# A change to a kernel

A Trainium2 kernel in Tile for eight cores. Each change is traced through the code before it is run; then its result is given, and at the end why.

## The inputs

From the reference program:

~~~python
kernel_name = 'mk_conv_preact_d2_conv_nhwc768_c8d5a5'
~~~

The reference program's inputs, by name, type and shape, before any split over the cores:

~~~text
x: bfloat16 [4, 32, 32, 768]
L0_conv_Wq: bfloat16 [768, 768]
L0_conv_bq: bfloat16 [768]
L0_conv_Wk: bfloat16 [768, 768]
L0_conv_bk: bfloat16 [768]
L0_conv_Wv: bfloat16 [768, 768]
L0_conv_bv: bfloat16 [768]
L0_conv_Wp: bfloat16 [768, 768]
L0_conv_bp: bfloat16 [768]
L0_conv_rel_h: bfloat16 [63, 64]
L0_conv_rel_w: bfloat16 [63, 64]
L1_conv_qkv_w: bfloat16 [2304, 768]
L1_conv_out_w: bfloat16 [768, 768]
~~~

## The kernel

This version passes the check below. Parts that the changes do not touch are left out, as marked.

~~~python
from contextlib import ExitStack
import numpy as np
import ml_dtypes
import concourse.tile as tile
from concourse import bass, mybir
from concourse.libnrt import PhysicalAddress, get_dma_mask_from_physical, logical_to_physical_core_id
BF = mybir.dt.bfloat16
F32 = mybir.dt.float32
ALU = mybir.AluOpType
ACTF = mybir.ActivationFunctionType
ENG = mybir.EngineType
C = 768
NC = 6
HD = 64
OWN, HALO = 512, 96
MY = OWN + HALO
T = 1024
BIG = -30000.0
BIGD = 2.0 ** 60
def input_shard_spec():
    return {}
def _slot_rows(h):
    if h == 0:
        return list(range(32))
    return list(range(16, 32)) + [13, 14, 15] + list(range(0, 13))
# ... lines 26 to 56 left out
def kernel(tc, ins, outs):
# ... lines 58 to 68 left out
    avg_d = nc.inline_tensor(bf((half @ half.T).reshape(3, 128, 384).transpose(1, 0, 2)), "c_avg")
    ones_np = np.ones((128, 2, 64), np.float32)
    ones_np[96:, 1] = 0
    ones_d = nc.inline_tensor(bf(ones_np), "c_ones")
    gather = [nc.dram_tensor(f"gather_buf{i}", [8, n, C], BF) for i, n in enumerate((128, 128, 128, 64, 64))]
    pid = nc.partition_id(engines=[ENG.SP, ENG.Activation])
    h = pid % 2
    G = [list(range(8))]
    with ExitStack() as es:
        con = es.enter_context(tc.sbuf_pool(name="con", bufs=1))
        ident = con.tile([128, 128], BF, name="ident")
        ones = con.tile([128, 2, 64], BF, name="ones")
        avg = con.tile([128, 3, 384], BF, name="avg")
        bq_b = con.tile([128, 3], BF, name="bq_b")
        bk_b = con.tile([128, 3], BF, name="bk_b")
        bp_b = con.tile([128, 6], BF, name="bp_b")
        bvl = con.tile([128, 6], BF, name="bvl")
        bias_f = con.tile([128, 12], F32, name="bias_f")
        nhalf = con.tile([128, 3], F32, name="nhalf")
        flg = con.tile([128, 28], F32, name="flg")
        tiny = con.tile([128, 1], F32, name="tiny")
        zt = con.tile([128, 288], BF, name="zt")
        xT = con.tile([128, NC, T], BF, name="xT")
        wp = con.tile([128, NC, C], BF, name="wp")
        OT = con.tile([128, 3, T], BF, name="OT")
        OTr = [con.tile([128, MY], BF, name=f"OTr{p}") for p in range(3)]
        wtall = con.tile([128, 8, 6, 384], BF, name="wtall")
        st_mine = [con.tile([128, 3, 2], F32, name=f"st_mine{i}") for i in range(2)]
        st_peer = [con.tile([128, 3, 2], F32, name=f"st_peer{i}") for i in range(2)]
        cc = es.enter_context(tc.collective(
            replica_groups=G, sems=14,
            shared_outs=[t[:] for t in OTr] + [wtall[:], st_peer[0][:], st_peer[1][:]] + [g[:, :, :] for g in gather]))
        S_W, S_O, S_ST, S_G = 0, 1, 4, 6
        def arm_info(arm, to):
            r = arm.logical % 8
            tp = logical_to_physical_core_id(arm.logical - r + to, arm.node_id_4)
            pa = PhysicalAddress.from_phys(tp)
            mask_ = get_dma_mask_from_physical(int(arm) % 128, tp)
            return dict(pid=pa.pnc, routing_id=pa.rid, dma_engine_mask=mask_), bin(mask_).count("1")
        ei = 0
        def evac(out_, in_, bias=None, scale=None, eng=None):
            nonlocal ei
            if eng is None:
                eng = "va"[ei % 2] if not (bias is not None and scale is not None) else "v"
                ei += 1
            if eng == "v":
                if bias is None and scale is None:
                    nc.vector.tensor_copy(out_, in_)
                elif scale is None:
                    nc.vector.tensor_scalar(out_, in_, bias, None, ALU.add)
                elif bias is None:
# ... lines 120 to 122 left out
            else:
# ... lines 124 to 128 left out
                else:
                    nc.scalar.activation(out_, in_, ACTF.Identity, bias=bias)
        def mm64(o, lhsT, rhs, start, stop, **kw):
            m = o.shape[0]
            for a in range(0, m, 64):
                b = min(a + 64, m)
                nc.tensor.matmul(o[a:b], lhsT=lhsT[:, a:b], rhs=rhs, start=start, stop=stop, **kw)
        def bank():
            return psm.tile([128, 512], F32, name="pa", tag="a")
        def bank2():
            return psm.tile([128, 2, 512], F32, name="pss", tag="s")
        def bank_o():
            return psm.tile([128, 512], F32, name="po", tag="o")
        keep = es.enter_context(ExitStack())
        sb0 = keep.enter_context(tc.sbuf_pool(name="sb0", bufs=1))
        QA = sb0.tile([128, 6, T], BF, name="QA")
        KA = sb0.tile([128, 6, T], BF, name="KA")
        VA = sb0.tile([128, 8, 384], BF, name="VA")
        sbp = keep.enter_context(tc.sbuf_pool(name="sbp", bufs=4))
        tr = keep.enter_context(ExitStack())
        sbx = tr.enter_context(tc.sbuf_pool(name="sbx", bufs=1))
        xn = sbx.tile([128, NC, T], BF, name="xn")
        wq = sbx.tile([128, NC, 384], BF, name="wq")
        wk = sbx.tile([128, NC, 384], BF, name="wk")
        wv = sbx.tile([128, NC, 384], BF, name="wv")
        wnat = sbx.tile([128, 3, C], BF, name="wnat")
        wts = sbx.tile([128, 6, 384], BF, name="wts")
        Rh = sbx.tile([128, 32, 32], BF, name="Rh")
        Rw = sbx.tile([128, 32, 32], BF, name="Rw")
        selh = sbx.tile([63, 1024], BF, name="selh")
        selw = sbx.tile([63, 1024], BF, name="selw")
        relh = sbx.tile([63, 2, 64], BF, name="relh")
        relw = sbx.tile([63, 2, 64], BF, name="relw")
        xnat = [sbx.tile([128, C], BF, name=f"xnat{t}") for t in range(8)]
        with tc.manual_schedule(engines={ENG.SP, ENG.Activation, ENG.Pool}):
            nc.scalar.dma_start(out=ident[:], in_=ident_d[:, :])
            starts = []
            for t in range(4):
                starts.append((t, 0, 128, pid * 512 + t * 128))
            inb = lambda v, hi: nc.s_assert_within(v, 0, hi, skip_runtime_bounds_check_because="the core index is 0..7")
            starts.append((4, 0, 96, inb(pid * 512 + 512 - h * 608, 4000)))
            rest = inb(pid * 512 + 608 - h * 1120, 3680)
# ... lines 171 to 173 left out
            for i, (t, p0, n, st) in enumerate(starts):
                eng = nc.sync if i % 2 == 0 else nc.scalar
                eng.dma_start(out=xnat[t][p0:p0 + n, :], in_=xf[bass.ds(st, n), :])
            nc.scalar.preload_act_table_set("natural_log_exp_and_others")
            for i in range(2):
                nc.gpsimd.dma_start(out=relw[:, i, :], in_=ins["L0_conv_rel_w"][:, :])
                nc.gpsimd.dma_start(out=relh[:, i, :], in_=ins["L0_conv_rel_h"][:, :])
            nc.gpsimd.dma_start(out=selw[:], in_=selw_d[:, :])
            nc.gpsimd.dma_start(out=avg[:], in_=avg_d[:, :, :])
            nc.gpsimd.dma_start(out=ones[:], in_=ones_d[:, :, :])
            nc.sync.dma_start(out=selh[:], in_=selh_d[bass.ds(h, 1), :, :].rearrange("o p f -> (o p) f"))
            wsl = lambda n: ins[n][:, bass.ds(h * 384, 384)].rearrange("(c p) f -> p c f", p=128)
            nc.sync.dma_start(out=wq[:], in_=wsl("L0_conv_Wq"))
            for arm in tc.SwitchCoreId([ENG.SP], n=128):
                r = arm.logical % 8
                if r < 6:
                    srcw = ins["L1_conv_qkv_w"][r * 384:(r + 1) * 384, :]
                else:
                    srcw = ins["L1_conv_out_w"][(r - 6) * 384:(r - 5) * 384, :]
                nc.sync.dma_start(out=wnat[:], in_=srcw.rearrange("(b p) d -> p b d", p=128))
            nc.sync.dma_start(out=wk[:], in_=wsl("L0_conv_Wk"))
            nc.sync.dma_start(out=wv[:], in_=wsl("L0_conv_Wv"))
            for par in range(2):
                o = KA[:].rearrange("p (a b) t -> p a b t", b=2)[64 * (1 - par):64 * (1 - par) + 64, :, par, :]
                for a in range(3):
                    nc.sync.dma_start(out=o[:, a, :], in_=oh_d[:, :])
            wpr = ins["L0_conv_Wp"]
            nc.sync.dma_start(out=wp[:, 0:3, :], in_=wpr[bass.ds(h * 384, 384), :].rearrange("(c p) f -> p c f", p=128))
            nc.sync.dma_start(out=wp[:, 3:6, :], in_=wpr[bass.ds(384 - h * 384, 384), :].rearrange("(c p) f -> p c f", p=128))
            with nc.allow_non_contiguous_dma("small bias loads"):
                vec = lambda n, o, l: ins[n][bass.ds(o, l)].rearrange("(c p) -> p c", p=128)
                nc.scalar.dma_start(out=bq_b[:], in_=vec("L0_conv_bq", h * 384, 384))
                nc.scalar.dma_start(out=bk_b[:], in_=vec("L0_conv_bk", h * 384, 384))
                nc.sync.dma_start(out=bvl[:, 0:3], in_=vec("L0_conv_bv", h * 384, 384))
                nc.sync.dma_start(out=bvl[:, 3:6], in_=vec("L0_conv_bv", 384 - h * 384, 384))
                nc.gpsimd.dma_start(out=bp_b[:], in_=ins["L0_conv_bp"].rearrange("(c p) -> p c", p=128))
        nc.gpsimd.memset(nhalf[:], -0.5)
        nc.gpsimd.memset(flg[:], 0.0)
        nc.gpsimd.memset(zt[:], 0.0)
        nc.gpsimd.memset(tiny[:], 1.0 / BIGD)
        class Norm:
            def __init__(self, pool, name):
                self.mv = pool.tile([128, 6, 2], F32, name=f"mv{name}")
                self.sq = pool.tile([128, 6], F32, name=f"sq{name}")
                self.hl = pool.tile([128, 2, 6, 2], BF, name=f"hl{name}")
                self.g = [pool.tile([128, 3, 2], F32, name=f"g{name}{i}") for i in range(2)]
                self.t = [pool.tile([128, 3], F32, name=f"t{name}{i}") for i in range(2)]
                self.r = [pool.tile([128, 3], F32, name=f"r{name}{i}") for i in range(2)]
                self.nb = [pool.tile([128, 3], F32, name=f"nb{name}{i}") for i in range(2)]
            def sums(self, hf, ps, shift=None):
                cs = slice(3 * hf, 3 * hf + 3)
                mv, hl = self.mv, self.hl
                if shift is not None:
                    nc.vector.tensor_add(mv[:, cs, 0], mv[:, cs, 0], shift)
                nc.vector.tensor_mul(self.sq[:, cs], mv[:, cs, 0], mv[:, cs, 0])
                nc.vector.tensor_add(mv[:, cs, 1], mv[:, cs, 1], self.sq[:, cs])
                nc.vector.tensor_copy(hl[:, 0, cs, :], mv[:, cs, :])
                nc.vector.tensor_sub(hl[:, 1, cs, :], mv[:, cs, :], hl[:, 0, cs, :])
                for co in range(3):
                    near = [(k, ci) for k in range(2) for ci in range(3) if abs(ci - co) < 2]
                    for k, ci in near:
                        mm64(ps[:, co, :], avg[:, ci, co * 128:(co + 1) * 128], hl[:, k, 3 * hf + ci, :], (k, ci) == near[0], (k, ci) == near[-1], skip_group_check=True)
            def rstd_a(self, hf):
                g, t = self.g[hf], self.t[hf]
                nc.vector.tensor_mul(t[:], g[:, :, 0], g[:, :, 0])
                nc.vector.scalar_tensor_tensor(t[:], g[:, :, 1], 1e-5, t[:], ALU.add, ALU.subtract)
                nc.gpsimd.tensor_tensor(self.r[hf][:], t[:], nhalf[:], ALU.pow)
            def rstd_b(self, hf):
                nc.vector.scalar_tensor_tensor(self.nb[hf][:], self.g[hf][:, :, 0], -1.0, self.r[hf][:], ALU.mult, ALU.mult)
            def scale(self, c):
                return self.r[c // 3][:, c % 3:c % 3 + 1], self.nb[c // 3][:, c % 3:c % 3 + 1]
        n0 = Norm(con, "n0")
        bn0 = con.tile([128, 6, 2, 6], F32, name="bn0")
        ms = es.enter_context(ExitStack())
        ps0 = ms.enter_context(tc.psum_pool(name="ps0", bufs=1))
        ms.enter_context(tc.manual_schedule(engines={ENG.PE, ENG.DVE, ENG.Activation}))
        xps = [[ps0.tile([128, 2, 512], BF, name=f"xps{hf}{j}") for j in range(3)] for hf in range(2)]
        def x_half(hf):
            for t in range(4):
                for c in range(NC):
                    nc.tensor.transpose(xps[hf][c // 2][:, c % 2, t * 128:(t + 1) * 128], xnat[4 * hf + t][:, c * 128:(c + 1) * 128], ident[:])
        def x_stats(hf, j):
            for c in (2 * j, 2 * j + 1):
                nc.vector.bn_stats(bn0[:, c, hf, :], xps[hf][j][:, c % 2, :])
            nc.scalar.copy(xT[:, 2 * j:2 * j + 2, hf * 512:hf * 512 + 512], xps[hf][j][:])
        def aggr(c):
            nc.vector.bn_aggr(n0.mv[:, c, :], bn0[:, c, :, :])
        def x_norm(c, eng):
            sc, sh = n0.scale(c)
            if eng == "a":
                nc.scalar.activation(xn[:, c, :], xT[:, c, :], ACTF.Identity, bias=sh, scale=sc)
            else:
                nc.vector.tensor_scalar(xn[:, c, :], xT[:, c, :], sc, sh, ALU.mult, ALU.add)
        x_half(0)
        for j in range(3):
            x_stats(0, j)
        x_half(1)
        for j in range(2):
            x_stats(1, j)
        for c in range(3):
            aggr(c)
        gps = [ps0.tile([128, 3, 2], F32, name=f"gps{hf}") for hf in range(2)]
        n0.sums(0, gps[0])
        for c in (4, 5):
            nc.vector.bn_stats(bn0[:, c, 1, :], xps[1][2][:, c % 2, :])
        nc.vector.tensor_scalar(n0.g[0][:], gps[0][:], 1.0 / 24, None, ALU.mult)
        n0.rstd_a(0)
        for c in range(3, 6):
            aggr(c)
        n0.sums(1, gps[1])
        nc.scalar.copy(xT[:, 4:6, 512:1024], xps[1][2][:])
        n0.rstd_b(0)
        x_norm(0, "v")
        x_norm(1, "a")
        nc.vector.tensor_scalar(n0.g[1][:], gps[1][:], 1.0 / 24, None, ALU.mult)
        n0.rstd_a(1)
        x_norm(2, "v")
        n0.rstd_b(1)
        x_norm(3, "v")
        x_norm(4, "a")
        x_norm(5, "v")
        nc.vector.tensor_copy(bias_f[:, 0:3], bq_b[:])
        nc.vector.tensor_copy(bias_f[:, 3:6], bk_b[:])
        ms.close()
        psx = es.enter_context(ExitStack())
        psm = psx.enter_context(tc.psum_pool(name="psm", bufs=2, reuse_waits="tile"))
        def gather_weights():
            for c in range(NC):
                ps = psm.tile([128, 384], BF, name="pswt", tag="o")
                for b in range(3):
                    nc.tensor.transpose(ps[:, b * 128:(b + 1) * 128], wnat[:, b, c * 128:(c + 1) * 128], ident[:])
                evac(wts[:, c, :], ps[:])
            return cc.remote_dma_broadcast_einops(
                wtall[:].rearrange("p r c f -> p r (c f)"), wts[:].rearrange("p c f -> p (c f)"),
                remote_sem=cc.sems[S_W], repeat="R p f -> S p R f")
        late = [None]
        def qk_half(w, p, i, dst, bias0, scale, ps=None):
            if ps is None:
                ps = bank()[:]
            for c in range(NC):
                mm64(ps, w[:, c, p * 128:(p + 1) * 128], xn[:, c, i * 512:(i + 1) * 512], c == 0, c == NC - 1)
            for par in range(2):
                pr = slice(64 * par, 64 * par + 64)
                evac(dst[pr, 2 * p + par, i * 512:(i + 1) * 512], ps[pr, :], bias_f[pr, bias0 + p:bias0 + p + 1], scale, late[0])
        def v_tile(t):
            ps = bank()
            for c in range(NC):
                mm64(ps[:, 0:384], xn[:, c, t * 128:(t + 1) * 128], wv[:, c, :], c == 0, c == NC - 1)
            evac(VA[:, t, :], ps[:, 0:384])
        def rel_bias(p, i, ps=None):
            if ps is None:
                ps = bank()[:]
# ... lines 326 to 348 left out
        inc_w = gather_weights()
        def inverse(pd, dst, fcol):
            nc.vector.tensor_scalar(dst, pd, BIGD, None, ALU.min, ALU.max, accum_out=flg[:, 2 * fcol:2 * fcol + 1])
            nc.scalar.activation(dst, dst, ACTF.Ln, bias=tiny[:])
            nc.scalar.activation(dst, dst, ACTF.Exp, scale=-1.0, accum_out=flg[:, 2 * fcol + 1:2 * fcol + 2])
        def bias_p():
            bps = psm.tile([128, 6], F32, name="psbp", tag="a")
            for m in range(NC):
                for c in range(NC):
                    nc.tensor.matmul(bps[:, m:m + 1], lhsT=wp[:, c, m * 128:(m + 1) * 128], rhs=bvl[:, c:c + 1], start=c == 0, stop=c == NC - 1)
            nc.vector.tensor_add(bias_f[:, 6:12], bps[:], bp_b[:])
        L1 = {}
        def open_l1():
            tr.close()
            sb1 = keep.enter_context(tc.sbuf_pool(name="sb1", bufs=1, reuse_waits="tile"))
            QA1 = L1["QA1"] = sb1.tile([128, 12, OWN], BF, name="QA1")
            KA1 = L1["KA1"] = sb1.tile([128, 12, 640], BF, name="KA1")
            VA1 = L1["VA1"] = sb1.tile([128, 5, 768], BF, name="VA1")
            L1["x1"] = sb1.tile([128, NC, MY], BF, name="x1")
            L1["x1n"] = sb1.tile([128, NC, 640], BF, name="x1n")
# ... lines 369 to 383 left out
        def l0_scores(u):
            p, i, kt = units[u]
            ps = bank2()
            for par in range(2):
                hd = 2 * p + par
                mm64(ps[:, par, :], KA[:, hd, kt * 128:(kt + 1) * 128], QA[:, hd, i * 512:(i + 1) * 512], True, True)
            pt = sbp.tile([128, 2, 512], BF, name="pt")
            nc.scalar.activation(pt[:], ps[:], ACTF.Exp)
            state[u] = pt
        def l0_av(u):
            p, i, kt = units[u]
            pt = state.pop(u)
            if kt == 0:
                state["po"] = bank_o()
                state["acc"] = sbp.tile([128, 2, 512], BF, name="acc", bufs=2)
                state["p0"] = pt
            po, acc = state["po"], state["acc"]
            for par in range(2):
                hd = 2 * p + par
                nc.tensor.matmul(po[64 * par:64 * par + 64, :], lhsT=VA[:, kt, hd * 64:hd * 64 + 64], rhs=pt[:, par, :], start=kt == 0, stop=kt == 7, skip_group_check=True)
            if kt == 1:
                nc.vector.tensor_add(acc[:], state["p0"][:], pt[:])
            elif kt > 1:
                nc.vector.tensor_add(acc[:], acc[:], pt[:])
            if kt == 7:
                return lambda: l0_norm(p, i, po, acc)
        def l0_norm(p, i, po, acc):
            pd = bank()
            for par in range(2):
                nc.tensor.matmul(pd[64 * par:64 * par + 64, :], lhsT=ones[:, 0, :], rhs=acc[:, par, :], start=True, stop=True)
            rec = sbp.tile([128, 512], F32, name="rec", bufs=2)
            inverse(pd[:], rec[:], 2 * p + i)
            nc.vector.tensor_mul(OT[:, p, i * 512:(i + 1) * 512], po[:], rec[:])
            for arm in tc.SwitchCoreId([ENG.Pool], n=128):
                r = arm.logical % 8
                to, n = arm_info(arm, r ^ 1)
                if i:
                    sends = [(512, 512, 0)] if r % 2 == 0 else [(608, 416, 0), (512, 96, 416)]
                else:
                    sends = [(416, 96, 512)] if r % 2 == 0 else [(0, 96, 512)]
                for a, ln, d in sends:
                    cc.remote_dma(OTr[p][:, d:d + ln], OT[:, p, a:a + ln], remote_sem=cc.sems[S_O + p], **to)
                if i == 0:
                    cc.wait_inc(cc.sems[S_O + p], n * (3 if r % 2 == 0 else 2), acquire=[OTr[p][:]])
        pend = {}
        nu = len(units)
        for u in range(nu):
# ... lines 431 to 435 left out
            if u in pend:
                pend.pop(u)()
            late[0] = "v" if u >= 16 else None
            if u in fill:
                fill[u]()
        x1, x1n, QA1, KA1, VA1 = (L1[k] for k in ("x1", "x1n", "QA1", "KA1", "VA1"))
        cc.wait_inc(cc.sems[S_W], inc_w, acquire=[wtall[:]])
        pa, ph = [None] * 6, [None] * 6
        early = (0, 3, 1, 4)
        def main_only(ms):
            for m in ms:
                mm64(pa[m], ident[:], xT[:, m, 0:OWN], True, False, skip_group_check=True)
                for c in early:
                    src = OT[:, c, 0:OWN] if c < 3 else OTr[c - 3][:, 0:OWN]
                    mm64(pa[m], wp[:, c, m * 128:(m + 1) * 128], src, False, False, skip_group_check=True)
        def halo_only(ms, bank_):
            mm64(bank_, zt[:, 0:128], zt[:], True, False, skip_group_check=True)
            for m in ms:
                mm64(ph[m], ident[:], xT[:, m, OWN:MY], False, False, skip_group_check=True)
                for c in early:
                    src = OT[:, c, OWN:MY] if c < 3 else OTr[c - 3][:, OWN:MY]
                    mm64(ph[m], wp[:, c, m * 128:(m + 1) * 128], src, False, False, skip_group_check=True)
        ms = es.enter_context(ExitStack())
        l0_av(nu - 2)
        t2 = bank2()
        pa[0], pa[1] = t2[:, 0, :], t2[:, 1, :]
        main_only([0, 1])
        nx = l0_av(nu - 1)
        t2 = bank2()
        pa[2], pa[3] = t2[:, 0, :], t2[:, 1, :]
        main_only([2, 3])
        nx()
        for m in (4, 5):
            pa[m] = bank()[:]
            main_only([m])
        for k in range(2):
            t1 = bank_o()[:, 0:3 * HALO].rearrange("p (m t) -> p m t", m=3)
            for m in range(3):
                ph[3 * k + m] = t1[:, m, :]
            halo_only(range(3 * k, 3 * k + 3), t1.rearrange("p m t -> p (m t)"))
        ms.enter_context(tc.manual_schedule(engines={ENG.PE, ENG.DVE, ENG.Activation}))
        n1 = Norm(con, "n1")
        bn1 = con.tile([128, 6, 6], F32, name="bn1")
        def exchange(hf):
            for arm in tc.SwitchCoreId([ENG.Pool], n=128):
                r = arm.logical % 8
                to, n = arm_info(arm, r ^ 1)
                cc.remote_dma(st_peer[hf][:], st_mine[hf][:], remote_sem=cc.sems[S_ST + hf], **to)
                cc.wait_inc(cc.sems[S_ST + hf], n, acquire=[st_peer[hf][:]])
        def last_proj(*ms_):
            for m in ms_:
                for c in (2, 5):
                    src = OT[:, c, 0:OWN] if c < 3 else OTr[c - 3][:, 0:OWN]
                    mm64(pa[m], wp[:, c, m * 128:(m + 1) * 128], src, False, c == 5, skip_group_check=True)
            for m in ms_:
                nc.vector.bn_stats(bn1[:, m, :], pa[m])
                nc.scalar.activation(x1[:, m, 0:OWN], pa[m], ACTF.Identity, bias=bias_f[:, 6 + m:7 + m])
            for m in ms_:
                nc.vector.bn_aggr(n1.mv[:, m, :], bn1[:, m, :])
        def last_halo(m):
            for c in (2, 5):
                src = OT[:, c, OWN:MY] if c < 3 else OTr[c - 3][:, OWN:MY]
                mm64(ph[m], wp[:, c, m * 128:(m + 1) * 128], src, False, c == 5, skip_group_check=True)
        def halo_evac(m):
            nc.scalar.activation(x1[:, m, OWN:MY], ph[m], ACTF.Identity, bias=bias_f[:, 6 + m:7 + m])
        def send_sums(hf):
            ps = psm.tile([128, 3, 2], F32, name="gps", tag="s")
            n1.sums(hf, ps[:], bias_f[:, 6 + 3 * hf:9 + 3 * hf])
            nc.vector.tensor_scalar(st_mine[hf][:], ps[:], 0.5 / 24, None, ALU.mult)
            exchange(hf)
        def recv_sums(hf):
            nc.vector.tensor_add(n1.g[hf][:], st_mine[hf][:], st_peer[hf][:])
            n1.rstd_a(hf)
        def x1_norm(hf):
            for c in range(3 * hf, 3 * hf + 3):
                sc, sh = n1.scale(c)
                nc.vector.tensor_scalar(x1n[:, c, 0:MY], x1[:, c, :], sc, sh, ALU.mult, ALU.add)
        for m in range(3):
            last_halo(m)
        last_proj(0, 1)
        last_proj(2, 3)
        for m in range(3, 6):
            last_halo(m)
        send_sums(0)
        last_proj(4)
        last_proj(5)
        send_sums(1)
        for m in range(6):
            halo_evac(m)
        recv_sums(0)
        n1.rstd_b(0)
        x1_norm(0)
        recv_sums(1)
        sbq = keep.enter_context(tc.sbuf_pool(name="sbq", bufs=4))
        def wblk(b, c):
            return wtall[:, b // 3, c, (b % 3) * 128:(b % 3) * 128 + 128]
        jobs = []
        def job(m, n, lhsT, rhs, ev):
            def run(ps, cs):
                for c in cs:
                    mm64(ps[0:m, 0:n], lhsT(c), rhs(c), c == 0, c == NC - 1)
            jobs.append((run, ev))
        def q_job(p):
            def ev(ps):
                for par in range(2):
                    pr = slice(64 * par, 64 * par + 64)
                    evac(QA1[pr, 2 * p + par, :], ps[pr, 0:OWN])
            job(128, OWN, lambda c: wblk(p, c), lambda c: x1n[:, c, 0:OWN], ev)
        def k_job(p):
            def ev(ps):
                for par in range(2):
                    pr = slice(64 * par, 64 * par + 64)
                    evac(KA1[pr, 2 * p + par, 0:512], ps[pr, :], scale=0.125)
            job(128, 512, lambda c: wblk(6 + p, c), lambda c: x1n[:, c, 0:512], ev)
        def kh_job(p3):
            def run(ps, cs):
                for p in range(3):
                    for c in cs:
                        mm64(ps[:, p * 128:(p + 1) * 128], wblk(6 + 3 * p3 + p, c), x1n[:, c, 512:640], c == 0, c == NC - 1, skip_group_check=True)
            def ev(ps):
                for par in range(2):
                    pr = slice(64 * par, 64 * par + 64)
                    kk = KA1[:].rearrange("p (a b) t -> p a b t", b=2)[pr, 3 * p3:3 * p3 + 3, par, 512:640]
                    evac(kk, ps[pr, 0:384].rearrange("p (a t) -> p a t", a=3), scale=0.125)
            jobs.append((run, ev))
        def v_job(t, hf):
            def ev(ps):
                evac(VA1[:, t, hf * 384:hf * 384 + 384], ps[:, 0:384])
            job(128, 384, lambda c: x1n[:, c, t * 128:t * 128 + 128], lambda c: wtall[:, 4 + hf, c, :], ev)
# ... lines 565 to 572 left out
        psx.close()
        psb = psx.enter_context(tc.psum_pool(name="psb", bufs=8, reuse_waits="tile"))
        def bank8():
            return psb.tile([128, 512], F32, name="pb")
        first = [bank8()[:] for _ in range(6)]
        nf = len(first)
        for k, (ps, (run, ev)) in enumerate(zip(first, jobs)):
            run(ps, range(0, 3))
            if k == 1:
                n1.rstd_b(1)
                x1_norm(1)
        for ps, (run, ev) in zip(first, jobs):
            run(ps, range(3, 6))
            ev(ps)
        ms.close()
        for run, ev in jobs[nf:]:
            ps = bank8()[:]
            run(ps, range(6))
            ev(ps)
        psx.close()
        psm = psx.enter_context(tc.psum_pool(name="psm1", bufs=2, reuse_waits="tile"))
        O1 = x1n[:].rearrange("p c t -> p (c t)")[:, 0:NC * OWN].rearrange("p (c t) -> p c t", c=NC)
        def blocks_of(t):
            if t == 0:
                return [(0, 0, 128), (1, 0, 128), (4, 0, 96)]
            if t == 3:
                return [(3, 0, 128), (2, 0, 128), (4, 32, 96)]
            return [(t, 0, 128), (t + 1, 32, 96), (t - 1, 0, 96)]
        def l1_scores(u):
            t, p = u // 6, u % 6
            ps = bank2()
            o = 0
            for kb, q0, nq in blocks_of(t):
                for par in range(2):
                    hd = 2 * p + par
                    mm64(ps[:, par, o:o + nq], KA1[:, hd, kb * 128:kb * 128 + 128], QA1[:, hd, t * 128 + q0:t * 128 + q0 + nq], True, True)
                o += nq
            pt = sbq.tile([128, 2, 352], BF, name="pt1")
            nc.scalar.activation(pt[:, :, 0:o], ps[:, :, 0:o], ACTF.Exp)
            state[u] = pt
        def l1_av(u):
# ... lines 614 to 628 left out
            if p % 3 == 2:
                rec = sbp.tile([128, 512], F32, name="rec", bufs=2)
                inverse(state["pd"][:, 0:384], rec[:, 0:384], 6 + 2 * t + p // 3)
                nc.vector.tensor_mul(O1[:, p - 2:p + 1, t * 128:(t + 1) * 128], po, rec[:, 0:384].rearrange("p (a q) -> p a q", a=3))
        def send_out(ot, n, row, i):
            sem, buf = cc.sems[S_G + i], gather[i]
            for arm in tc.SwitchCoreId([ENG.Pool, ENG.SP, ENG.Activation], n=128):
                r = arm.logical % 8
                if r:
                    to, _ = arm_info(arm, 0)
                    cc.remote_dma(buf[r, :, :], ot, remote_sem=sem, **to)
                else:
                    base = arm.logical
                    me = int(arm) % 128
                    cnt = sum(bin(get_dma_mask_from_physical(logical_to_physical_core_id(base + q, arm.node_id_4), me)).count("1") for q in range(1, 8))
                    nc.scalar.dma_start(out=out[row:row + n, :], in_=ot)
                    cc.wait_inc(sem, cnt, acquire=[buf[:, :, :]])
                    nc.sync.dma_start(out=out.rearrange("(r a) c -> r a c", r=8)[1:8, row:row + n, :], in_=buf[1:8, :, :])
        def l1_out(t):
            ot = sbq.tile([128, C], BF, name="ot", bufs=3)
            pss = [bank(), bank()]
            for cs in (range(0, 3), range(3, 6)):
                for hf in range(2):
                    ps = pss[hf]
                    for c in cs:
                        mm64(ps[:, 0:384], O1[:, c, t * 128:(t + 1) * 128], wtall[:, 6 + hf, c, :], c == 0, c == 5, skip_group_check=True)
                    if cs[0] == 0:
                        for k in range(3):
                            mm64(ps[:, k * 128:(k + 1) * 128], x1[:, 3 * hf + k, t * 128:(t + 1) * 128], ident[:], False, False, skip_group_check=True)
            for hf in range(2):
                evac(ot[:, hf * 384:(hf + 1) * 384], pss[hf][:, 0:384], eng="va"[hf])
            send_out(ot[:], 128, t * 128, t)
        def l1_out_last(t):
# ... lines 662 to 673 left out
            for k in range(2):
                ot = sbq.tile([64, C], BF, name="otl", bufs=2)
# ... lines 676 to 688 left out
~~~

## The check

Each version is built for the chip and then run in the instruction-level simulator with its race detector on. The run must end, and the outputs must be finite and agree with the reference within bounds. A version can fail by a data race, a semaphore race, a deadlock, NaN or inf, wrong values, a read of memory that it has not written, or a refusal by the build. The simulator fills memory that was never written with NaN and refuses most reads of bytes that still belong to an earlier tile. Tile gives a tile its slot at its first write; tiles of one tag take their slots in the order in which the code first writes them, while other ready work may be reordered; a deadlock over slots is found when the kernel is built. The race detector takes semaphore waits and drains, with what follows from them, as order. Queue order serves between TensorE's matmuls and transposes, except in the row-tile case below; on another engine it does not order a compute instruction's write after an earlier compute instruction's read, whatever the distance. It also counts as data races, when nothing orders them, two engines on one PSUM bank and 32-partition quadrant, reads included; two matmuls from different row tiles of one tiling mode into one bank and quadrant; and two Pool instructions in which different Q7 cores both read or both write the same 16 partitions, the cores being counted from each operand's start partition. A wait on an engine's compute instruction covers its earlier compute instructions. Most reads of SBUF or PSUM bytes last written under another tensor's name are refused, padding included.

## Change 1, to the kernel above

~~~diff
--- before.py
+++ after.py
@@ -84,21 +84,22 @@
         bp_b = con.tile([128, 6], BF, name="bp_b")
         bvl = con.tile([128, 6], BF, name="bvl")
         bias_f = con.tile([128, 12], F32, name="bias_f")
-        nhalf = con.tile([128, 3], F32, name="nhalf")
+        eps = con.tile([128, 1], F32, name="eps")
         flg = con.tile([128, 28], F32, name="flg")
         tiny = con.tile([128, 1], F32, name="tiny")
         zt = con.tile([128, 288], BF, name="zt")
         xT = con.tile([128, NC, T], BF, name="xT")
         wp = con.tile([128, NC, C], BF, name="wp")
         OT = con.tile([128, 3, T], BF, name="OT")
-        OTr = [con.tile([128, MY], BF, name=f"OTr{p}") for p in range(3)]
+        OTr = [con.tile([128, OWN], BF, name=f"OTr{p}") for p in range(3)]
+        OTh = [con.tile([128, HALO], BF, name=f"OTh{p}") for p in range(3)]
         wtall = con.tile([128, 8, 6, 384], BF, name="wtall")
         st_mine = [con.tile([128, 3, 2], F32, name=f"st_mine{i}") for i in range(2)]
         st_peer = [con.tile([128, 3, 2], F32, name=f"st_peer{i}") for i in range(2)]
         cc = es.enter_context(tc.collective(
-            replica_groups=G, sems=14,
-            shared_outs=[t[:] for t in OTr] + [wtall[:], st_peer[0][:], st_peer[1][:]] + [g[:, :, :] for g in gather]))
-        S_W, S_O, S_ST, S_G = 0, 1, 4, 6
+            replica_groups=G, sems=15,
+            shared_outs=[t[:] for t in OTr + OTh] + [wtall[:], st_peer[0][:], st_peer[1][:]] + [g[:, :, :] for g in gather]))
+        S_W, S_O, S_ST, S_G, S_H = 0, 1, 4, 6, 11
         def arm_info(arm, to):
             r = arm.logical % 8
             tp = logical_to_physical_core_id(arm.logical - r + to, arm.node_id_4)
@@ -160,8 +161,10 @@
         relh = sbx.tile([63, 2, 64], BF, name="relh")
         relw = sbx.tile([63, 2, 64], BF, name="relw")
         xnat = [sbx.tile([128, C], BF, name=f"xnat{t}") for t in range(8)]
+        nc.gpsimd.memset(zt[:], 0.0)
         with tc.manual_schedule(engines={ENG.SP, ENG.Activation, ENG.Pool}):
             nc.scalar.dma_start(out=ident[:], in_=ident_d[:, :])
+            nc.gpsimd.dma_start(out=ones[:], in_=ones_d[:, :, :])
             starts = []
             for t in range(4):
                 starts.append((t, 0, 128, pid * 512 + t * 128))
@@ -180,7 +183,6 @@
                 nc.gpsimd.dma_start(out=relh[:, i, :], in_=ins["L0_conv_rel_h"][:, :])
             nc.gpsimd.dma_start(out=selw[:], in_=selw_d[:, :])
             nc.gpsimd.dma_start(out=avg[:], in_=avg_d[:, :, :])
-            nc.gpsimd.dma_start(out=ones[:], in_=ones_d[:, :, :])
             nc.sync.dma_start(out=selh[:], in_=selh_d[bass.ds(h, 1), :, :].rearrange("o p f -> (o p) f"))
             wsl = lambda n: ins[n][:, bass.ds(h * 384, 384)].rearrange("(c p) f -> p c f", p=128)
             nc.sync.dma_start(out=wq[:], in_=wsl("L0_conv_Wq"))
@@ -207,91 +209,70 @@
                 nc.sync.dma_start(out=bvl[:, 0:3], in_=vec("L0_conv_bv", h * 384, 384))
                 nc.sync.dma_start(out=bvl[:, 3:6], in_=vec("L0_conv_bv", 384 - h * 384, 384))
                 nc.gpsimd.dma_start(out=bp_b[:], in_=ins["L0_conv_bp"].rearrange("(c p) -> p c", p=128))
-        nc.gpsimd.memset(nhalf[:], -0.5)
+        nc.gpsimd.memset(eps[:], 1e-5)
         nc.gpsimd.memset(flg[:], 0.0)
-        nc.gpsimd.memset(zt[:], 0.0)
         nc.gpsimd.memset(tiny[:], 1.0 / BIGD)
         class Norm:
-            def __init__(self, pool, name):
-                self.mv = pool.tile([128, 6, 2], F32, name=f"mv{name}")
-                self.sq = pool.tile([128, 6], F32, name=f"sq{name}")
-                self.hl = pool.tile([128, 2, 6, 2], BF, name=f"hl{name}")
-                self.g = [pool.tile([128, 3, 2], F32, name=f"g{name}{i}") for i in range(2)]
-                self.t = [pool.tile([128, 3], F32, name=f"t{name}{i}") for i in range(2)]
-                self.r = [pool.tile([128, 3], F32, name=f"r{name}{i}") for i in range(2)]
-                self.nb = [pool.tile([128, 3], F32, name=f"nb{name}{i}") for i in range(2)]
-            def sums(self, hf, ps, shift=None):
-                cs = slice(3 * hf, 3 * hf + 3)
-                mv, hl = self.mv, self.hl
-                if shift is not None:
-                    nc.vector.tensor_add(mv[:, cs, 0], mv[:, cs, 0], shift)
-                nc.vector.tensor_mul(self.sq[:, cs], mv[:, cs, 0], mv[:, cs, 0])
-                nc.vector.tensor_add(mv[:, cs, 1], mv[:, cs, 1], self.sq[:, cs])
-                nc.vector.tensor_copy(hl[:, 0, cs, :], mv[:, cs, :])
-                nc.vector.tensor_sub(hl[:, 1, cs, :], mv[:, cs, :], hl[:, 0, cs, :])
-                for co in range(3):
-                    near = [(k, ci) for k in range(2) for ci in range(3) if abs(ci - co) < 2]
+            def __init__(self, name, n, c0):
+                self.n, self.c0 = n, c0
+                self.hl = con.tile([128, 2, n, 2], BF, name=f"hl{name}")
+                self.g = con.tile([128, n, 2], F32, name=f"g{name}")
+                self.t = con.tile([128, n], F32, name=f"t{name}")
+                self.r = con.tile([128, n], F32, name=f"r{name}")
+                self.nb = con.tile([128, n], F32, name=f"nb{name}")
+            def sums(self, ps, src):
+                hl = self.hl
+                nc.vector.tensor_copy(hl[:, 0], src)
+                nc.vector.tensor_sub(hl[:, 1], src, hl[:, 0])
+                for co in range(self.n):
+                    near = [(k, ci) for k in range(2) for ci in range(self.n) if ci // 3 == co // 3 and abs(ci - co) < 2]
                     for k, ci in near:
-                        mm64(ps[:, co, :], avg[:, ci, co * 128:(co + 1) * 128], hl[:, k, 3 * hf + ci, :], (k, ci) == near[0], (k, ci) == near[-1], skip_group_check=True)
-            def rstd_a(self, hf):
-                g, t = self.g[hf], self.t[hf]
+                        mm64(ps[:, co, :], avg[:, ci % 3, co % 3 * 128:(co % 3 + 1) * 128], hl[:, k, ci, :], (k, ci) == near[0], (k, ci) == near[-1], skip_group_check=True)
+            def rstd(self):
+                g, t, r = self.g, self.t, self.r
                 nc.vector.tensor_mul(t[:], g[:, :, 0], g[:, :, 0])
-                nc.vector.scalar_tensor_tensor(t[:], g[:, :, 1], 1e-5, t[:], ALU.add, ALU.subtract)
-                nc.gpsimd.tensor_tensor(self.r[hf][:], t[:], nhalf[:], ALU.pow)
-            def rstd_b(self, hf):
-                nc.vector.scalar_tensor_tensor(self.nb[hf][:], self.g[hf][:, :, 0], -1.0, self.r[hf][:], ALU.mult, ALU.mult)
+                nc.vector.tensor_sub(t[:], g[:, :, 1], t[:])
+                nc.scalar.activation(t[:], t[:], ACTF.Ln, bias=eps[:])
+                nc.scalar.activation(r[:], t[:], ACTF.Exp, scale=-0.5)
+                nc.vector.scalar_tensor_tensor(self.nb[:], g[:, :, 0], -1.0, r[:], ALU.mult, ALU.mult)
             def scale(self, c):
-                return self.r[c // 3][:, c % 3:c % 3 + 1], self.nb[c // 3][:, c % 3:c % 3 + 1]
-        n0 = Norm(con, "n0")
-        bn0 = con.tile([128, 6, 2, 6], F32, name="bn0")
+                k = c - self.c0
+                return self.r[:, k:k + 1], self.nb[:, k:k + 1]
+        n0 = Norm("n0", 6, 0)
         ms = es.enter_context(ExitStack())
         ps0 = ms.enter_context(tc.psum_pool(name="ps0", bufs=1))
+        sb_sq = ms.enter_context(tc.sbuf_pool(name="sbsq", bufs=8))
         ms.enter_context(tc.manual_schedule(engines={ENG.PE, ENG.DVE, ENG.Activation}))
         xps = [[ps0.tile([128, 2, 512], BF, name=f"xps{hf}{j}") for j in range(3)] for hf in range(2)]
-        def x_half(hf):
-            for t in range(4):
+        csum = ps0.tile([128, 6, 2], F32, name="csum")
+        nc.tensor.matmul(csum[:].rearrange("p c k -> p (c k)"), lhsT=zt[:, 0:128], rhs=zt[:, 0:12], start=True, stop=False, skip_group_check=True)
+        xsq = [sb_sq.tile([128, C], BF, name="xsq") for _ in range(8)]
+        def x_sums(t):
+            for c in range(NC):
+                cs = slice(c * 128, c * 128 + 128)
+                nc.tensor.matmul(csum[:, c, 0:1], lhsT=xnat[t][:, cs], rhs=ones[:, 0, 0:1], start=False, stop=t == 7, skip_group_check=True)
+                nc.tensor.matmul(csum[:, c, 1:2], lhsT=xsq[t][:, cs], rhs=ones[:, 0, 0:1], start=False, stop=t == 7, skip_group_check=True)
+        for t in range(8):
+            nc.vector.tensor_mul(xsq[t][:], xnat[t][:], xnat[t][:])
+        for hf in range(2):
+            for t in range(4 * hf, 4 * hf + 4):
                 for c in range(NC):
-                    nc.tensor.transpose(xps[hf][c // 2][:, c % 2, t * 128:(t + 1) * 128], xnat[4 * hf + t][:, c * 128:(c + 1) * 128], ident[:])
-        def x_stats(hf, j):
-            for c in (2 * j, 2 * j + 1):
-                nc.vector.bn_stats(bn0[:, c, hf, :], xps[hf][j][:, c % 2, :])
-            nc.scalar.copy(xT[:, 2 * j:2 * j + 2, hf * 512:hf * 512 + 512], xps[hf][j][:])
-        def aggr(c):
-            nc.vector.bn_aggr(n0.mv[:, c, :], bn0[:, c, :, :])
-        def x_norm(c, eng):
+                    nc.tensor.transpose(xps[hf][c // 2][:, c % 2, (t % 4) * 128:(t % 4 + 1) * 128], xnat[t][:, c * 128:(c + 1) * 128], ident[:])
+                if t:
+                    x_sums(t - 1)
+            for j in range(3):
+                nc.scalar.copy(xT[:, 2 * j:2 * j + 2, hf * 512:hf * 512 + 512], xps[hf][j][:])
+        x_sums(7)
+        gps = ps0.tile([128, 6, 2], F32, name="gps")
+        n0.sums(gps, csum[:])
+        nc.vector.tensor_scalar(n0.g[:], gps[:], 1.0 / (24 * T), None, ALU.mult)
+        n0.rstd()
+        for c in range(NC):
             sc, sh = n0.scale(c)
-            if eng == "a":
+            if c in (1, 4):
                 nc.scalar.activation(xn[:, c, :], xT[:, c, :], ACTF.Identity, bias=sh, scale=sc)
             else:
                 nc.vector.tensor_scalar(xn[:, c, :], xT[:, c, :], sc, sh, ALU.mult, ALU.add)
-        x_half(0)
-        for j in range(3):
-            x_stats(0, j)
-        x_half(1)
-        for j in range(2):
-            x_stats(1, j)
-        for c in range(3):
-            aggr(c)
-        gps = [ps0.tile([128, 3, 2], F32, name=f"gps{hf}") for hf in range(2)]
-        n0.sums(0, gps[0])
-        for c in (4, 5):
-            nc.vector.bn_stats(bn0[:, c, 1, :], xps[1][2][:, c % 2, :])
-        nc.vector.tensor_scalar(n0.g[0][:], gps[0][:], 1.0 / 24, None, ALU.mult)
-        n0.rstd_a(0)
-        for c in range(3, 6):
-            aggr(c)
-        n0.sums(1, gps[1])
-        nc.scalar.copy(xT[:, 4:6, 512:1024], xps[1][2][:])
-        n0.rstd_b(0)
-        x_norm(0, "v")
-        x_norm(1, "a")
-        nc.vector.tensor_scalar(n0.g[1][:], gps[1][:], 1.0 / 24, None, ALU.mult)
-        n0.rstd_a(1)
-        x_norm(2, "v")
-        n0.rstd_b(1)
-        x_norm(3, "v")
-        x_norm(4, "a")
-        x_norm(5, "v")
         nc.vector.tensor_copy(bias_f[:, 0:3], bq_b[:])
         nc.vector.tensor_copy(bias_f[:, 3:6], bk_b[:])
         ms.close()
@@ -420,11 +401,11 @@
                 if i:
                     sends = [(512, 512, 0)] if r % 2 == 0 else [(608, 416, 0), (512, 96, 416)]
                 else:
-                    sends = [(416, 96, 512)] if r % 2 == 0 else [(0, 96, 512)]
+                    sends = [(416, 96, 0)] if r % 2 == 0 else [(0, 96, 0)]
+                dst, sem = (OTr[p], cc.sems[S_O + p]) if i else (OTh[p], cc.sems[S_H + p])
                 for a, ln, d in sends:
-                    cc.remote_dma(OTr[p][:, d:d + ln], OT[:, p, a:a + ln], remote_sem=cc.sems[S_O + p], **to)
-                if i == 0:
-                    cc.wait_inc(cc.sems[S_O + p], n * (3 if r % 2 == 0 else 2), acquire=[OTr[p][:]])
+                    cc.remote_dma(dst[:, d:d + ln], OT[:, p, a:a + ln], remote_sem=sem, **to)
+                cc.wait_inc(sem, n * (2 if i and r % 2 == 0 else 1), acquire=[dst[:]])
         pend = {}
         nu = len(units)
         for u in range(nu):
@@ -441,7 +422,7 @@
         x1, x1n, QA1, KA1, VA1 = (L1[k] for k in ("x1", "x1n", "QA1", "KA1", "VA1"))
         cc.wait_inc(cc.sems[S_W], inc_w, acquire=[wtall[:]])
         pa, ph = [None] * 6, [None] * 6
-        early = (0, 3, 1, 4)
+        early = (0, 3, 1, 4, 5)
         def main_only(ms):
             for m in ms:
                 mm64(pa[m], ident[:], xT[:, m, 0:OWN], True, False, skip_group_check=True)
@@ -452,8 +433,8 @@
             mm64(bank_, zt[:, 0:128], zt[:], True, False, skip_group_check=True)
             for m in ms:
                 mm64(ph[m], ident[:], xT[:, m, OWN:MY], False, False, skip_group_check=True)
-                for c in early:
-                    src = OT[:, c, OWN:MY] if c < 3 else OTr[c - 3][:, OWN:MY]
+                for c in (0, 3, 1, 4):
+                    src = OT[:, c, OWN:MY] if c < 3 else OTh[c - 3][:]
                     mm64(ph[m], wp[:, c, m * 128:(m + 1) * 128], src, False, False, skip_group_check=True)
         ms = es.enter_context(ExitStack())
         l0_av(nu - 2)
@@ -474,58 +455,50 @@
                 ph[3 * k + m] = t1[:, m, :]
             halo_only(range(3 * k, 3 * k + 3), t1.rearrange("p m t -> p (m t)"))
         ms.enter_context(tc.manual_schedule(engines={ENG.PE, ENG.DVE, ENG.Activation}))
-        n1 = Norm(con, "n1")
+        n1 = [Norm(f"n1{hf}", 3, 3 * hf) for hf in range(2)]
         bn1 = con.tile([128, 6, 6], F32, name="bn1")
+        mv1 = con.tile([128, 6, 2], F32, name="mv1")
+        sq1 = con.tile([128, 6], F32, name="sq1")
         def exchange(hf):
             for arm in tc.SwitchCoreId([ENG.Pool], n=128):
                 r = arm.logical % 8
                 to, n = arm_info(arm, r ^ 1)
                 cc.remote_dma(st_peer[hf][:], st_mine[hf][:], remote_sem=cc.sems[S_ST + hf], **to)
                 cc.wait_inc(cc.sems[S_ST + hf], n, acquire=[st_peer[hf][:]])
-        def last_proj(*ms_):
-            for m in ms_:
-                for c in (2, 5):
-                    src = OT[:, c, 0:OWN] if c < 3 else OTr[c - 3][:, 0:OWN]
-                    mm64(pa[m], wp[:, c, m * 128:(m + 1) * 128], src, False, c == 5, skip_group_check=True)
+        def x1_evac(m):
+            nc.scalar.activation(x1[:, m, 0:OWN], pa[m], ACTF.Identity, bias=bias_f[:, 6 + m:7 + m])
+        for m in range(6):
+            mm64(pa[m], wp[:, 2, m * 128:(m + 1) * 128], OT[:, 2, 0:OWN], False, True, skip_group_check=True)
+        for m in range(6):
+            for c, src in ((2, OT[:, 2, OWN:MY]), (5, OTh[2][:])):
+                mm64(ph[m], wp[:, c, m * 128:(m + 1) * 128], src, False, c == 5, skip_group_check=True)
+        for hf in range(2):
+            ms_ = range(3 * hf, 3 * hf + 3)
+            cs = slice(3 * hf, 3 * hf + 3)
             for m in ms_:
                 nc.vector.bn_stats(bn1[:, m, :], pa[m])
-                nc.scalar.activation(x1[:, m, 0:OWN], pa[m], ACTF.Identity, bias=bias_f[:, 6 + m:7 + m])
             for m in ms_:
-                nc.vector.bn_aggr(n1.mv[:, m, :], bn1[:, m, :])
-        def last_halo(m):
-            for c in (2, 5):
-                src = OT[:, c, OWN:MY] if c < 3 else OTr[c - 3][:, OWN:MY]
-                mm64(ph[m], wp[:, c, m * 128:(m + 1) * 128], src, False, c == 5, skip_group_check=True)
-        def halo_evac(m):
+                nc.vector.bn_aggr(mv1[:, m, :], bn1[:, m, :])
+            nc.vector.tensor_add(mv1[:, cs, 0], mv1[:, cs, 0], bias_f[:, 6 + 3 * hf:9 + 3 * hf])
+            nc.vector.tensor_mul(sq1[:, cs], mv1[:, cs, 0], mv1[:, cs, 0])
+            nc.vector.tensor_add(mv1[:, cs, 1], mv1[:, cs, 1], sq1[:, cs])
+            for m in ((0, 1), (2, 3))[hf]:
+                x1_evac(m)
+            gps = psm.tile([128, 3, 2], F32, name="gps", tag="s")
+            n1[hf].sums(gps, mv1[:, cs, :])
+            nc.vector.tensor_scalar(st_mine[hf][:], gps[:], 0.5 / 24, None, ALU.mult)
+            exchange(hf)
+        for m in (4, 5):
+            x1_evac(m)
+        for m in range(6):
             nc.scalar.activation(x1[:, m, OWN:MY], ph[m], ACTF.Identity, bias=bias_f[:, 6 + m:7 + m])
-        def send_sums(hf):
-            ps = psm.tile([128, 3, 2], F32, name="gps", tag="s")
-            n1.sums(hf, ps[:], bias_f[:, 6 + 3 * hf:9 + 3 * hf])
-            nc.vector.tensor_scalar(st_mine[hf][:], ps[:], 0.5 / 24, None, ALU.mult)
-            exchange(hf)
-        def recv_sums(hf):
-            nc.vector.tensor_add(n1.g[hf][:], st_mine[hf][:], st_peer[hf][:])
-            n1.rstd_a(hf)
         def x1_norm(hf):
+            nc.vector.tensor_add(n1[hf].g[:], st_mine[hf][:], st_peer[hf][:])
+            n1[hf].rstd()
             for c in range(3 * hf, 3 * hf + 3):
-                sc, sh = n1.scale(c)
+                sc, sh = n1[hf].scale(c)
                 nc.vector.tensor_scalar(x1n[:, c, 0:MY], x1[:, c, :], sc, sh, ALU.mult, ALU.add)
-        for m in range(3):
-            last_halo(m)
-        last_proj(0, 1)
-        last_proj(2, 3)
-        for m in range(3, 6):
-            last_halo(m)
-        send_sums(0)
-        last_proj(4)
-        last_proj(5)
-        send_sums(1)
-        for m in range(6):
-            halo_evac(m)
-        recv_sums(0)
-        n1.rstd_b(0)
         x1_norm(0)
-        recv_sums(1)
         sbq = keep.enter_context(tc.sbuf_pool(name="sbq", bufs=4))
         def wblk(b, c):
             return wtall[:, b // 3, c, (b % 3) * 128:(b % 3) * 128 + 128]
@@ -578,9 +551,7 @@
         nf = len(first)
         for k, (ps, (run, ev)) in enumerate(zip(first, jobs)):
             run(ps, range(0, 3))
-            if k == 1:
-                n1.rstd_b(1)
-                x1_norm(1)
+        x1_norm(1)
         for ps, (run, ev) in zip(first, jobs):
             run(ps, range(3, 6))
             ev(ps)
@@ -643,7 +614,8 @@
                     cnt = sum(bin(get_dma_mask_from_physical(logical_to_physical_core_id(base + q, arm.node_id_4), me)).count("1") for q in range(1, 8))
                     nc.scalar.dma_start(out=out[row:row + n, :], in_=ot)
                     cc.wait_inc(sem, cnt, acquire=[buf[:, :, :]])
-                    nc.sync.dma_start(out=out.rearrange("(r a) c -> r a c", r=8)[1:8, row:row + n, :], in_=buf[1:8, :, :])
+                    v = out.rearrange("(r a) c -> r (a c)", r=8)[1:8, row * C:(row + n) * C]
+                    nc.sync.dma_start(out=v.rearrange("r (s x) -> s r x", s=16), in_=buf[1:8, :, :].rearrange("r a c -> r (a c)").rearrange("r (s x) -> s r x", s=16))
         def l1_out(t):
             ot = sbq.tile([128, C], BF, name="ot", bufs=3)
             pss = [bank(), bank()]
~~~

### Trace

1. Hunks in order.
   - Tiles: `nhalf` becomes `eps [128,1]`. `OTr` shrinks to 512 columns, and `OTh [128,96]` is new. `sems` goes from 14 to 15 with `S_H = 11`.
   - `zt` memset and `ones` DMA move earlier.
   - `Norm` is rewritten: `rstd` uses ScalarE Ln/Exp in place of Pool `pow`.
   - First norm: `bn_stats` is replaced by matmul column sums in `csum`, with squares in `xsq` (pool `sbsq`, 8 slots).
   - `l0_norm`: i=1 goes to `OTr`/`S_O`, i=0 to `OTh`/`S_H`, each with its own wait.
   - `early` gains 5, and the halo reads `OTh`.
   - The second norm is regrouped (`mv1`, `sq1`, two `Norm`s), and `x1_norm(1)` moves after the first half of the jobs.
   - The final output DMA is reshaped to 16 × 7 × x.

2. `ps0` banks. Six `xps` tiles of 2×512 bf16 take 2 KiB each, so six banks. `csum` and `gps` take one each: eight of eight, as the two old `gps` did.

3. `csum` accumulation. Does a later `start=False` matmul meet a defined bit? `lhsT=zt[:, 0:128], rhs=zt[:, 0:12], start=True` writes 0 to all 128 partitions and 12 columns and sets their bits. The Trainium skill's PSUM page says a start clears the whole bank in the quadrants written; no other start targets this bank, because transposes go to `xps` and group sums to `gps`. For t=0, `csum[:, 0, 0:1]` adds the first tile; t=3 and t=7 add likewise, and `x_sums(7)` runs after the loops. Eight contributions are made per column, none doubled: hf=0 calls 0..2, hf=1 calls 3..6, then 7.

4. Operands there. `lhsT=xnat[t][:, cs]` is 128 tokens by 128 channels and `rhs=ones[:, 0, 0:1]` is 128×1, giving 128 channels by 1. Plane 0 of `ones` is entirely one; the zeroed part is `[96:, 1]`. A one-column moving operand also appears in `bias_p`. `ones` is filled by the gpsimd DMA, and `zt` by the memset, both traced before these reads.

5. Group sums. For co=4, `near` keeps ci 3,4,5, and `avg[:, ci % 3, 128:256]` matches the old second-half block. For co=0, ci is 0,1; for co=5, ci is 4,5. Each co finishes its start..stop before the next starts, so clearing bits loses nothing. `tensor_sub(hl[:, 1], src, hl[:, 0])` has one PSUM input and one SBUF input, which VectorE may take.

6. Scaling and precision. Old moments were means over T divided by 24; new ones are sums divided by `24 * T`. Column 1 is a sum of squares, and `rstd` subtracts the squared mean. Does bf16 `xsq` hurt? Each square carries at most about 2^-8 relative rounding, averaged over 24,576 terms, and `hl` keeps a high and a low bf16 part. The variance error is far below bf16 output noise unless the mean dwarfs the deviation, which the drawn float32 inputs give no sign of.

7. Ln/Exp. exp(-0.5·ln(var+eps)) equals the former power. `eps` is memset to 1e-5 on Pool and read as a [128,1] bias. The preloaded set `natural_log_exp_and_others` holds both functions, and ScalarE may write SBUF fp32. The t chain DVE → ACT → DVE is cross-engine on tracked tiles, so Tile emits the waits.

8. `sbsq` space: 8×1536 = 12 KiB on top. Printed tiles come to roughly 72 KiB in `con`, 30 in `sb0`, 16 in `sbp` and 55 in `sbx`; with 12 added, about 185 of 208 KiB. The hunk adds no later peak. `sbq` may land on former `xsq` bytes, but `pt1` is written before it is read, and the `xsq` readers ended in the first norm.

9. `l0_norm` counts. Even r receives from an odd peer: i=1 sends (608,416→0) and (512,96→416), two sends filling 512 columns; the wait is 2n. Odd r receives one 512 send; the wait is n. For i=0 each side sends 96 columns to offset 0, and the wait is n. `S_O+p` covers 1..3, `S_H+p` 11..13, and `S_G` with five gathers 6..10: no sharing, all below 15. Could Pool now block in a cycle? Both peers issue their sends before waiting within one arm, so the i=1 wait needs only the peer's earlier send.

10. Which half comes first? The old wait at i==0 for three sends on even cores needs i=1 sent earlier, so i=1 precedes i=0. The `units` lines are left out, but the old cumulative wait fixes this. Then `early` with 5 at `main_only([0, 1])`: `OTr[2]` is acquired in `l0_norm(2,1)`, which is popped from `pend` inside the loop; only the last unit's closure runs as `nx()`. The acquire therefore precedes the read, and OT chunk 2, columns 0:512, still waits for the later `wp[:, 2, ...]` matmul.

11. Accumulation coverage. `pa[m]`: ident, 0,3,1,4,5, then 2 with stop. `ph[m]`: ident, 0,3,1,4, then 2 and 5 via `OTh[2]`. All six chunks enter once each.

12. `psm` tag "s": its two slots hold pa0/1 and pa2/3. `gps` for hf=0 comes after `bn_stats` 0–2 and `x1_evac(0), (1)`, so the first slot is free. For hf=1, stats 3–5 and `x1_evac(2), (3)` precede the second. Does the manual PE order block? PE has already issued every `pa` and `ph` matmul before either `sums`, so DVE and ACT can drain. DVE and ACT reads of one `pa` bank belong to one tile, which Tile serialises.

13. `mv1`: `bn_aggr` fills columns m, then the bias shift and square follow before `sums`. `scale` subtracts `c0`, so c=3..5 maps to 0..2. `st_mine` with 0.5/24 on both peers sums to the mean. `x1_norm(1)` precedes `run(ps, range(3, 6))`, whose operands are chunks 3..5; the first halves touch chunks 0..2 only.

14. Output DMA. For n=128, 98,304 elements /16 = 6,144: both sides are 16×7×6144. For n=64 it is 3,072. Rows `row..row+n` of each core are contiguous, so source and destination orders agree, in DRAM on both sides.

15. Weighing: nothing found breaks. The riskiest new access is the early read of `OTr[2]`, closed by `cc.wait_inc(sem, n * (2 if i and r % 2 == 0 else 1), acquire=[dst[:]])` at i=1. Residual doubt lies in the left-out lines and in any spare semaphores the collective wants. The forecast is a pass.

Verdict before the run: it passes the check (chance of passing: 82 in 100).

### Result

The version passed the check.

## Why change 1 passed

A near version deadlocked:

~~~text
concourse.bass_interp.DeadlockException: Deadlock detected!
Tile gps_4076 (needed by I-4079, InstMatmult from kernel.py::136) is waiting for a slot of tag 'a' of pool 'psm' (bufs=2); all of that tag's slots are held by pa_3924, pa_3937.
If the tiles on a line above must be live at the same time, raise bufs= for their tag or give some of them another tag.
Core 0, ins I-4080, InstMatmult from kernel.py::136 deadlocked waiting for instruction I-4079, InstMatmult from kernel.py::136 to start in instruction I-4080
Core 0, ins I-4081, InstMatmult from kernel.py::136 deadlocked waiting for instruction I-4080, InstMatmult from kernel.py::136 to start in instruction I-4081
[cut]
~~~

From that version to this one:

~~~diff
--- before.py
+++ after.py
@@ -466,4 +466,6 @@
                 cc.remote_dma(st_peer[hf][:], st_mine[hf][:], remote_sem=cc.sems[S_ST + hf], **to)
                 cc.wait_inc(cc.sems[S_ST + hf], n, acquire=[st_peer[hf][:]])
+        def x1_evac(m):
+            nc.scalar.activation(x1[:, m, 0:OWN], pa[m], ACTF.Identity, bias=bias_f[:, 6 + m:7 + m])
         for m in range(6):
             mm64(pa[m], wp[:, 2, m * 128:(m + 1) * 128], OT[:, 2, 0:OWN], False, True, skip_group_check=True)
@@ -481,10 +483,12 @@
             nc.vector.tensor_mul(sq1[:, cs], mv1[:, cs, 0], mv1[:, cs, 0])
             nc.vector.tensor_add(mv1[:, cs, 1], mv1[:, cs, 1], sq1[:, cs])
-            gps = psm.tile([128, 3, 2], F32, name="gps", tag="a")
+            for m in ((0, 1), (2, 3))[hf]:
+                x1_evac(m)
+            gps = psm.tile([128, 3, 2], F32, name="gps", tag="s")
             n1[hf].sums(gps, mv1[:, cs, :])
             nc.vector.tensor_scalar(st_mine[hf][:], gps[:], 0.5 / 24, None, ALU.mult)
             exchange(hf)
-        for m in (0, 1, 2, 4, 5, 3):
-            nc.scalar.activation(x1[:, m, 0:OWN], pa[m], ACTF.Identity, bias=bias_f[:, 6 + m:7 + m])
+        for m in (4, 5):
+            x1_evac(m)
         for m in range(6):
             nc.scalar.activation(x1[:, m, OWN:MY], ph[m], ACTF.Identity, bias=bias_f[:, 6 + m:7 + m])
~~~

The place that could most easily have broken is the PSUM slot for `gps` in the second norm. Under `tc.manual_schedule(engines={ENG.PE, ENG.DVE, ENG.Activation})` those engines keep code order, so a tile needing a slot must not wait for a release that stands behind its own reader. This rule follows from the code and the message.

In the near version `gps` had `tag="a"`, and the message says its slots were "held by pa_3924, pa_3937". These are `pa[4]` and `pa[5]`, the last two tiles that the code takes from tag "a" before `gps`. Their first readers, `bn_stats` 4 and 5, come in the hf=1 trip, behind the hf=0 `tensor_scalar` that reads `gps`. The `gps` matmul waited for the slot, and VectorE waited for that matmul.

Here `gps = psm.tile([128, 3, 2], F32, name="gps", tag="s")` draws on the two `bank2()` slots: one holds `pa[0]`, `pa[1]`, the other `pa[2]`, `pa[3]`. At hf=0, `bn_stats` 0 to 2 and `x1_evac(0)`, `x1_evac(1)` stand earlier, which frees the first slot. At hf=1, `bn_stats` 3 and `x1_evac(2)`, `x1_evac(3)` do the same for the second. The loop `for m in ((0, 1), (2, 3))[hf]:` puts those evacuations ahead. The kernel before the change also used tag "s", with `last_proj(0, 1)` and `last_proj(2, 3)` ahead of `send_sums(0)`.

On a chip. No chip run of this version is shown, and a pass in the simulator leaves that open.

The trace in hindsight. The forecast was right. Step 12 decided it: it names tag "s", both slots, and the reads that free each before its `gps`.

Step 10 has a false inference: "needs i=1 sent earlier". By default `cc.wait_inc` declares a coming count and itself holds no engine, so the old total at i==0 did not prove the order of `units`, which is left out. The better evidence is that `main_only` leaves chunk 2 of `OT`, columns 0:512, until after `nx()`, which makes i=0 the last norm likely. The pass agrees.

Step 9 asks "Could Pool now block in a cycle?" and answers as if the wait ran on Pool; the default `wait_inc` itself executes nothing. Step 15 ranked the `OTr[2]` read above the slot order, where the near version broke. The result settles the space and semaphore doubts.

To carry over. When a PSUM tile is taken from a tag whose slots still hold live accumulators under a manual schedule, check that every reader of one holder stands ahead of the new tile's first write and its readers on each engine's queue.
